# A change to a kernel

A Trainium2 kernel in Tile. Each change is traced through the code before it is run; then its result is given, and at the end why.

## The inputs

From the reference program:

~~~python
kernel_name = 'mk_gnn_ffn_d2_gnn_r8_e9f0b8'
~~~

The reference program's inputs, by name, type and shape:

~~~text
x: float32 [6250, 256]
src: int32 [100000]
dst: int32 [100000]
edge_weight: float32 [100000]
L0_gnn_W1: float32 [256, 256]
L0_gnn_al1: float32 [2, 128]
L0_gnn_ar1: float32 [2, 128]
L0_gnn_b1: float32 [2, 128]
L0_gnn_W2: float32 [256, 256]
L0_gnn_al2: float32 [1, 256]
L0_gnn_ar2: float32 [1, 256]
L0_gnn_b2: float32 [1, 256]
L0_ffn_Wg: float32 [256, 8]
L0_ffn_bg: float32 [8]
L0_ffn_W1: float32 [8, 256, 512]
L0_ffn_b1: float32 [8, 512]
L0_ffn_W2: float32 [8, 512, 256]
L0_ffn_b2: float32 [8, 256]
L1_gnn_W1: float32 [256, 256]
L1_gnn_b1: float32 [256]
L1_gnn_W2: float32 [256, 256]
L1_gnn_b2: float32 [256]
L1_gnn_gamma: float32 [256]
L1_gnn_beta: float32 [256]
L1_ffn_Wr: float32 [256, 8]
L1_ffn_br: float32 [8]
L1_ffn_W1: float32 [8, 256, 512]
L1_ffn_b1: float32 [8, 512]
L1_ffn_W2: float32 [8, 512, 256]
L1_ffn_b2: float32 [8, 256]
L1_ffn_gamma: float32 [256]
L1_ffn_beta: float32 [256]
~~~

## The kernel

This version passes the check below. Parts that the changes do not touch are left out, as marked.

~~~python
import math
from contextlib import ExitStack
import numpy as np
import concourse.bacc as bacc
import concourse.bass as bass
import concourse.bass_utils as bass_utils
import concourse.tile as tile
from concourse import mybir
from concourse._compat import with_exitstack
from concourse.masks import make_identity
F32 = mybir.dt.float32
BF16 = mybir.dt.bfloat16
# ... lines 13 to 15 left out
OP = mybir.AluOpType
# ... lines 17 to 22 left out
P = 128
NP = 125
D = 256
KD = D // P
CH = 17
G = CH * P
TB = 4
TG = 7
TL = 5
# ... lines 32 to 36 left out
def network(ctx: ExitStack, tc: tile.TileContext, a, out, n_nodes: int, n_edges: int):
    nc = tc.nc
    NT = a["x"].shape[0] // NP
    NE, _, F = a["L0_ffn_W1"].shape
    KF = F // P
# ... lines 42 to 46 left out
    const = ctx.enter_context(tc.tile_pool(name="const", bufs=1))
    dram = ctx.enter_context(tc.tile_pool(name="dram", bufs=1, space=DRAM))
    held = ctx.enter_context(tc.tile_pool(name="held", bufs=1))
# ... lines 50 to 67 left out
    pidx = const.tile([P, 1], F32, name="pidx")
# ... lines 69 to 75 left out
    some = held.tile([1, 1], I32, name="some")
# ... lines 77 to 97 left out
        nc.sync.dma_start(t, bass.AP(tensor=ap.tensor, offset=ap.offset, ap=[[0, P], [1, n]]))
        return t
    def edge_ranges():
        CW = -(-n_edges // P)
        with tc.tile_pool(name="rng", bufs=1) as pool, tc.tile_pool(
            name="rng_ps", bufs=2, space=PSUM
        ) as ps:
# ... lines 105 to 125 left out
            after = pool.tile([P, P], F32, name="after")
# ... lines 127 to 161 left out
            nc.vector.scalar_tensor_tensor(
                c(6), bad, float(n_edges), c(6), op0=OP.mult, op1=OP.add
# ... lines 164 to 169 left out
            nc.vector.tensor_scalar(
                more, jg, c(6), None, op0=OP.is_lt, op1=OP.add, accum_out=c(7)
# ... lines 172 to 175 left out
            nc.vector.tensor_scalar(c(14), c(13), -1.0, 1.0, op0=OP.mult, op1=OP.add)
            p = ps.tile([P, 512], F32, name="p")
            nc.tensor.matmul(
                p[:, :NT], c(14).to_broadcast([NT, P]), identf[:NT, :NT], start=True, stop=True
# ... lines 180 to 183 left out
            nc.vector.scalar_tensor_tensor(c(9), c(9), -float(G), c(5), op0=OP.mult, op1=OP.add)
# ... lines 185 to 198 left out
            nc.vector.tensor_scalar(kf, kf, pidx, None, op0=OP.is_le, op1=OP.add, accum_out=tq)
            nc.vector.scalar_tensor_tensor(c0_row, tq, -float(CH), pidx, op0=OP.mult, op1=OP.add)
            nc.vector.tensor_scalar(c0_row, c0_row, 0.0, None, op0=OP.is_equal)
# ... lines 202 to 205 left out
            for g in range(NG):
                nc.vector.tensor_scalar(
                    row_base[:, g : g + 1], tq, float(g * TG * NP), None, op0=OP.add
# ... lines 209 to 213 left out
            for w in range(0, IW, 512):
                step = pool.tile([NT, 512], F32, name="step", bufs=2)
                nc.vector.tensor_scalar(step, it[:, w : w + 512], cum, None, op0=OP.is_ge)
                p = ps.tile([P, 512], F32, name="p")
                nc.tensor.matmul(p[:1, :], ones[:NT, 0:1], step, start=True, stop=True)
# ... lines 219 to 222 left out
                nc.tensor.matmul(p[:1, :], c(11), step, start=True, stop=True)
# ... lines 224 to 236 left out
    def edge_lists():
        R = TG * CH
        with tc.tile_pool(name="lst", bufs=2) as pool, tc.tile_pool(
            name="lst_ps", bufs=2, space=PSUM
        ) as ps:
            for g in range(NG):
# ... lines 243 to 250 left out
                for j, off in enumerate(offs):
                    s = slice(j * CH, (j + 1) * CH)
                    nc.sync.dma_start(
                        raw[s], a["edges"][bass.ds(off, G), :].rearrange("(c p) k -> c p k", p=P)
                    )
                    nc.sync.dma_start(
                        wraw[s], a["edge_weight"][bass.ds(off, G), :].rearrange("(c p) k -> c (p k)", p=P)
                    )
                sf = pool.tile([R, P], F32, name="sf")
                nc.scalar.copy(sf[:rows], raw[:rows, :, 0])
# ... lines 261 to 266 left out
                nc.scalar.copy(db[:rows], df[:rows])
                nc.sync.dma_start(dl_d[t0 * CH : t0 * CH + rows, :], db[:rows])
                pt = ps.tile([P, 4, P], F32, name="pt")
                nc.tensor.matmul(
                    pt[:rows, 3, 0:1], prior[:rows, :rows], df[:rows, P - 1 : P], start=True, stop=True
                )
                for i, v in enumerate((sf, df, wraw)):
                    nc.tensor.transpose(pt[:, i, :rows], v[:rows], identf[:rows, :rows])
# ... lines 275 to 278 left out
                nc.vector.tensor_tensor(new[:rows, 0:1], df[:rows, 0:1], pt[:rows, 3, 0:1], OP.not_equal)
# ... lines 280 to 284 left out
                nc.vector.tensor_copy(src_all[:, s], pt[:, 0, :rows])
                nc.vector.tensor_copy(dl_all[:, s], pt[:, 1, :rows])
                nc.vector.tensor_scalar(w_all[:, s], pt[:, 2, :rows], 0.0, None, op0=OP.max)
# ... lines 288 to 291 left out
    def normalize(pool, outs, ins, keep=None):
        n, p = len(ins), ins[0].shape[0]
        mv = keep if keep is not None else pool.tile([P, TB, 2], F32, name="mv")
        for j, x in enumerate(ins):
            st = pool.tile([P, 6], F32, name="st", bufs=4)
            nc.vector.bn_stats(st[:p], x)
            nc.vector.bn_aggr(mv[:p, j, :], st[:p])
        nc.scalar.activation(mv[:p, :n, 1:2], mv[:p, :n, 1:2], AF.Sqrt, bias=eps[:p])
        nc.vector.reciprocal(mv[:p, :n, 1:2], mv[:p, :n, 1:2])
        for j, (o, x) in enumerate(zip(outs, ins)):
            nc.vector.tensor_scalar(
                o, x, mv[:p, j, 0:1], mv[:p, j, 1:2], op0=OP.subtract, op1=OP.mult
            )
    def transpose_to(xT, ps, ins, func=AF.Copy):
        n, q = len(ins), ins[0].shape[0]
        for k in range(KD):
            pt = ps.tile([P, TB, P], F32, name="pt")
            for j, x in enumerate(ins):
                nc.tensor.transpose(pt[:, j, :q], x[:, k * P : (k + 1) * P], identf[:q, :q])
            nc.scalar.activation(
                xT[:, k, : n * q].rearrange("p (j q) -> p j q", q=q), pt[:, :n, :q], func
# ... lines 313 to 315 left out
    def gat_weights(pool, W, al, ar, H):
# ... lines 317 to 319 left out
        for s, v in enumerate((al, ar)):
            vb = row_to_all(pool, v, f"vb{s}")
            for h in range(H):
                for k in range(KD):
                    pr = pool.tile([P, D], F32, name="pr", bufs=2)
                    nc.vector.tensor_mul(pr[:, :d], wl[:, k, h * d : (h + 1) * d], vb[:, h * d : (h + 1) * d])
                    nc.vector.tensor_reduce(
                        wl[:, k, D + s * H + h : D + s * H + h + 1], pr[:, :d], AX.X, OP.add
                    )
        return wl
    def cur_pools(st):
        return dict(
            rec=st.enter_context(tc.tile_pool(name="e_rec", bufs=1)),
# ... lines 333 to 339 left out
    def gather(pl, table, width, off, base):
        rec = pl["rec"].tile([P, CH, 2], I32, name="rec")
        nc.sync.dma_start(
            rec, a["edges"][bass.ds(off, G), :].rearrange("(p c) k -> p c k", c=CH)
        )
        dl = pl["rec"].tile([P, CH], F32, name="dl")
        nc.vector.tensor_scalar(dl, rec[:, :, 1], base, None, op0=OP.subtract)
        z = pl["z"].tile([P, CH, width], F32, name="z")
        for c in range(CH):
            nc.gpsimd.indirect_dma_start(
                out=z[:, c, :], out_offset=None, in_=table[:, :],
                in_offset=bass.IndirectOffsetOnAxis(ap=rec[:, c, 0:1], axis=0),
            )
        return dl, z
    def sums(pl, dl, weight, z, parts):
        pacc = pl["acc"].tile([P, 512], F32, name="pacc")
        for h, (lo, hi) in enumerate(parts):
            wt = pl["m"].tile([P, CH, P], F32, name="wt", bufs=1)
            for c in range(CH):
                nc.vector.tensor_scalar(
                    wt[:, c, :], iota, dl[:, c : c + 1], weight[:, c, h : h + 1],
                    op0=OP.is_equal, op1=OP.mult,
                )
            for c in range(CH):
                nc.tensor.matmul(
                    pacc[:, lo:hi], wt[:, c, :], z[:, c, lo:hi], start=(c == 0), stop=(c == CH - 1)
                )
        return pacc
    def attend(pl, table, H, off, base, er_t, m_old):
        d = D // H
        w = gat_width(H)
        dl, z = gather(pl, table, w + H, off, base)
        nb = pl["m"].tile([P, CH, P], BF16, name="nb")
        for c in range(CH):
            nc.vector.tensor_scalar(
                nb[:, c, :], iota_b, dl[:, c : c + 1], -BIG, op0=OP.not_equal, op1=OP.mult
            )
        own = pl["m"].tile([P, CH, P], F32, name="own")
        groups = [(c, min(4, CH - c)) for c in range(0, CH, 4)]
        mxp = pl["rec"].tile([P, H, len(groups)], F32, name="mxp")
        for g, (c0, n) in enumerate(groups):
# ... lines 381 to 383 left out
            nc.scalar.activation(
                own[:, c0 : c0 + n, :], po[:, :n, :], AF.Identity, bias=1.0, scale=1.0 / BIG
            )
        for h in range(H):
            for g, (c0, n) in enumerate(groups):
                pm = pl["mx"].tile([P, 4, P], F32, name="pm")
                for j in range(n):
                    c = c0 + j
                    nc.tensor.matmul(pm[:, j, :], nb[:, c, :], identb, start=True, stop=False)
                    nc.tensor.matmul(
                        pm[:, j, :], z[:, c, w + h : w + h + 1].to_broadcast([P, P]), identf,
# ... lines 395 to 399 left out
        nc.vector.tensor_reduce(sm[:, 0:H], mxp, AX.X, OP.max)
# ... lines 401 to 407 left out
        for c in range(CH):
            nc.tensor.matmul(pe[:, c, :], own[:, c, :], em, start=True, stop=True)
        ex = pl["rec"].tile([P, CH, H], F32, name="ex")
        nc.vector.tensor_add(ex, z[:, :, w : w + H], pe[:, :, 0:H])
        nc.vector.scalar_tensor_tensor(ex, ex, SLOPE, ex, op0=OP.mult, op1=OP.max)
        nc.vector.tensor_sub(ex, ex, pe[:, :, H:])
        nc.vector.tensor_scalar(ex, ex, 0.0, None, op0=OP.min)
        nc.scalar.activation(ex, ex, AF.Exp)
        pacc = sums(pl, dl, ex, z, [(h * (d + 1), (h + 1) * (d + 1)) for h in range(H)])
        return pacc, em[:, H:]
    def general(acc, block):
# ... lines 419 to 421 left out
        with tc.For_i(0, any_, 1):
            nc.sync.dma_start(
                acc[0 : NT * NP, :].rearrange("(t p) w -> p t w", p=NP),
                blank[:NP, 0:wa].unsqueeze(1).to_broadcast([NP, NT, wa]),
# ... lines 426 to 428 left out
        with tc.For_i(0, n, 1) as i:
            off = at_edge(item_off[0:1, bass.ds(i, 1)], "it is clamped")
            t = nc.values_load(item_tile[0:1, bass.ds(i, 1)], engines=[DVE, SP], min_val=0,
                               max_val=NT - 1, skip_runtime_bounds_check_because="it is clamped")
            block(off, bass.ds(t, 1))
    def load_sums(pool, acc, w):
        any_ = nc.values_load(some[0:1, 0:1], engines=[SP], min_val=0, max_val=1,
                              skip_runtime_bounds_check_because="it is 0 or 1")
        def load(t):
            old = pool.tile([P, TL, w], F32, name="old", bufs=2)
            at = nc.s_assert_within(NT * NP - any_ * ((NT - t) * NP), min_val=0, max_val=NT * NP)
            rows = acc[bass.ds(at, TL * NP + P - NP), 0:w]
            nc.sync.dma_start(
                old, bass.AP(tensor=rows.tensor, offset=rows.offset, ap=[[w, P], [NP * w, TL], [1, w]])
# ... lines 443 to 447 left out
    def gat_general(H, table, er, acc, m_all):
# ... lines 449 to 451 left out
        with ExitStack() as st:
            pl = cur_pools(st)
            def block(off, ts):
# ... lines 455 to 461 left out
                nc.scalar.activation(fade, fade, AF.Exp)
                old = pl["rec"].tile([P, w], F32, name="old")
                nc.sync.dma_start(old[:NP], sums_of(acc, ts, w))
                for h in range(H):
                    s = slice(h * (d + 1), (h + 1) * (d + 1))
                    nc.vector.scalar_tensor_tensor(
                        old[:NP, s], old[:NP, s], fade[:NP, h : h + 1], pacc[:NP, s], op0=OP.mult, op1=OP.add
# ... lines 469 to 472 left out
    def mean_general(table, acc):
        w = D + 1
        with ExitStack() as st:
            pl = cur_pools(st)
            def block(off, ts):
                cur = pl["rec"].tile([P, 1], F32, name="cur")
                nc.vector.tensor_copy(cur, tile_base[:, ts])
                dl, z = gather(pl, table, w, off, cur)
                wr = pl["rec"].tile([P, CH, 1], F32, name="wr")
                nc.sync.dma_start(
                    wr, a["edge_weight"][bass.ds(off, G), :].rearrange("(p c) k -> p c k", c=CH)
                )
                nc.vector.tensor_scalar(wr, wr, 0.0, None, op0=OP.max)
                pacc = sums(pl, dl, wr, z, [(0, w)])
# ... lines 487 to 497 left out
    def fetch(pool, table, width, t):
        z = pool.tile([P, CH, width], F32, name="z")
        for c in range(CH):
            i = t * CH + c
            nc.gpsimd.indirect_dma_start(
                out=z[:, c, :], out_offset=None, in_=table[:, :],
                in_offset=bass.IndirectOffsetOnAxis(ap=src_all[:, i : i + 1], axis=0),
            )
        return z
    def hot(oh, px, c0, c1):
        n = c1 - c0
        nc.vector.tensor_tensor(
            oh[:, c0:c1], iota_b[:, 0:NP].unsqueeze(1).to_broadcast([P, n, NP]),
            px[:, c0:c1].unsqueeze(2).to_broadcast([P, n, NP]), OP.is_equal,
        )
    def gat_edges(H, table, er, er_d, acc, after):
        d = D // H
        w = gat_width(H)
# ... lines 516 to 522 stand in the diff
            zp = st.enter_context(tc.tile_pool(name="z", bufs=4))
            big = st.enter_context(tc.tile_pool(name="big", bufs=2))
            sml = st.enter_context(tc.tile_pool(name="sml", bufs=3))
            ps = st.enter_context(tc.tile_pool(name="ps", bufs=2, space=PSUM))
# ... lines 527 to 532 stand in the diff
                nc.vector.memset(el, 0.0)
                slots.append(el)
            masks = []
            for i in range(2):
                m = one.tile([HR, TL, 3 * P + 1], BF16, name=f"mask{i}")
                nc.vector.memset(m, -BIG)
                masks.append(m)
            ek = one.tile([NP, NT, 3, H], BF16, name="ek")
            pieces(one, lambda i: ek[:, :, i, :], er[:NP], [NP, NT, H], "ekr")
            def prefetch(t):
                s = S[t]
                if t % TL == 0:
                    m = masks[t // TL % 2]
                    for h in range(H):
                        nc.sync.dma_start(
                            m[h * HW : h * HW + CH],
                            bass.AP(
                                tensor=run_d.tensor, offset=run_d.offset + t * G,
                                ap=[[P, CH], [G, TL], [1, 3 * P + 1]],
                            ),
                        )
                    s["olds"] = load_old(t)
                else:
                    s["olds"] = S[t - 1]["olds"]
                s["old"] = s["olds"][:NP, t % TL, :]
                s["mask"] = masks[t // TL % 2][:, t % TL, :]
                s["dr"] = dr = big.tile([P, CH * P], BF16, name="dr", bufs=3)
                nc.sync.dma_start(
                    dr, bass.AP(tensor=dl_d.tensor, offset=dl_d.offset + t * G, ap=[[0, P], [1, G]])
# ... lines 562 to 597 stand in the diff
                    nc.scalar.copy(wt, S[t]["oh"])
            def scores(t):
                s = S[t]
                el, er3 = slots[t % SLOTS], s["er3"]
# ... lines 602 to 607 stand in the diff
                E = sml.tile([HR, P], F32, name="E")
                nc.vector.tensor_reduce(E, er3.rearrange("r i e -> r e i"), AX.X, OP.add)
                f = sml.tile([HR, 3 * P], F32, name="f", bufs=2)
                nc.vector.tensor_tensor_scan(f, s["mask"][:, 0 : 3 * P], pt, -BIG, op0=OP.add, op1=OP.max)
                g = sml.tile([HR, 2 * P], F32, name="g", bufs=2)
                nc.vector.tensor_tensor_scan(
                    g[:, ::-1], s["mask"][:, 3 * P : P : -1], f[:, 3 * P - 1 : P - 1 : -1], -BIG,
                    op0=OP.add, op1=OP.max,
                )
                v = sml.tile([HR, 2, P], F32, name="v", bufs=2)
                nc.vector.tensor_add(v[:, 0], pt[:, P : 2 * P], E)
# ... lines 619 to 626 stand in the diff
            def scale(t):
                s = S[t]
                z, wt, pq = s["z"], s["wt"], s["pq"]
                for c0, c1 in halves:
                    n = c1 - c0
                    if H == 1:
                        nc.vector.tensor_tensor(
                            wt[:, c0:c1], s["oh"][:, c0:c1],
                            pq[:, L + c0 : L + c1].unsqueeze(2).to_broadcast([P, n, NP]), OP.mult,
                        )
                    else:
                        for h in range(H):
                            zz = z[:, c0:c1, h * (d + 1) : (h + 1) * (d + 1)]
                            x = pq[:, L + h * HW + c0 : L + h * HW + c1]
                            nc.vector.tensor_tensor(
                                zz, zz, x.unsqueeze(2).to_broadcast([P, n, d + 1]), OP.mult
                            )
            def add_up(t, c0, c1):
                if t < 0:
                    return
                s = S[t]
                if c0 == 0:
                    s["pacc"] = ps.tile([P, 512], F32, name="pacc", bufs=1)
                for c in range(c0, c1):
                    nc.tensor.matmul(
                        s["pacc"][:NP, 0:w], s["wt"][:, c, :], s["z"][:, c, 0:w],
                        start=(c == 0), stop=(c == CH - 1),
                    )
            def end(t):
                s = S[t]
                nc.vector.scalar_tensor_tensor(
                    s["old"], s["pacc"][:NP, 0:w], keep[:NP, t : t + 1], s["old"],
                    op0=OP.mult, op1=OP.add,
# ... lines 660 to 705 stand in the diff
            zp = st.enter_context(tc.tile_pool(name="z", bufs=3))
            big = st.enter_context(tc.tile_pool(name="big", bufs=2))
            sml = st.enter_context(tc.tile_pool(name="sml", bufs=3))
            ps = st.enter_context(tc.tile_pool(name="ps", bufs=2, space=PSUM))
            S = [dict() for _ in range(NT)]
            load_old = load_sums(sml, acc, w)
            def prefetch(t):
                s = S[t]
                s["z"] = fetch(zp, table, w, t)
                s["olds"] = load_old(t) if t % TL == 0 else S[t - 1]["olds"]
                s["old"] = s["olds"][:NP, t % TL, :]
                s["after"] = after(t, sml, ps)
            def near(t):
                px = ps.tile([P, 64], F32, name="px")
                nc.scalar.copy(px[:, 0:CH], dl_all[:, t * CH : (t + 1) * CH])
                nc.scalar.copy(px[:, 32 : 32 + CH], w_all[:, t * CH : (t + 1) * CH])
                oh = big.tile([P, CH, NP], BF16, name="oh")
                hot(oh, px, 0, CH)
                S[t]["wt"] = wt = big.tile([P, CH, NP], F32, name="wt")
                nc.vector.tensor_tensor(
                    wt, oh, px[:, 32 : 32 + CH].unsqueeze(2).to_broadcast([P, CH, NP]), OP.mult
                )
            with tc.manual_schedule():
                prefetch(0)
                prefetch(1)
                near(0)
                for t in range(NT + 1):
                    if t < NT:
                        s = S[t]
# ... lines 735 to 740 left out
                        if t + 1 < NT:
                            near(t + 1)
                        nc.vector.scalar_tensor_tensor(
                            s["old"], pacc[:NP, 0:w], keep[:NP, t : t + 1], s["old"], op0=OP.mult, op1=OP.add
                        )
                        s["after"][0](s["old"])
                    if t > 0:
                        S[t - 1]["after"][1]()
                        S[t - 1].clear()
# ... lines 750 to 752 left out
    lists = tc.alloc_tile_pool(name="lists", bufs=1, side="right")
    src_all = lists.tile([P, NT * CH], I32, name="src_all")
    dl_all = lists.tile([P, NT * CH], F32, name="dl_all")
# ... lines 756 to 768 left out
    with tc.tile_pool(name="g1w", bufs=1) as wpool, tc.tile_pool(name="g1", bufs=2) as work, tc.tile_pool(
        name="g1p", bufs=2, space=PSUM
    ) as ps:
# ... lines 772 to 774 left out
        for t0, n in blocks:
# ... lines 776 to 778 left out
            xT = work.tile([P, KD, TB * NP], F32, name="xT")
            transpose_to(xT, ps, [xb[:, j, :] for j in range(n)])
            rows = work.tile([NP, TB, D + 4], F32, name="rows")
            heads = rows[:, :, 0 : D + 2].rearrange("p j (h f) -> p j h f", h=2)
            for j in range(n):
                nc.vector.memset(heads[:, j, :, 0:1], 1.0)
                pz = ps.tile([P, 512], F32, name="pz")
                for k in range(KD):
                    nc.tensor.matmul(
                        pz[:NP, : D + 4], xT[:, k, j * NP : (j + 1) * NP], wl[:, k, :],
                        start=(k == 0), stop=(k == KD - 1),
                    )
                nc.scalar.copy(
                    heads[:, j, :, 1:], pz[:NP, 0:D].rearrange("p (h f) -> p h f", h=2)
                )
                nc.vector.tensor_copy(rows[:, j, D + 2 :], pz[:NP, D : D + 2])
                nc.vector.tensor_copy(er1[:NP, t0 + j, :], pz[:NP, D + 2 : D + 4])
# ... lines 796 to 800 left out
        for v, k in ((er1_d, 6), (er2_d, 3)):
            nc.sync.dma_start(
                v[:, :, CH:, :].rearrange("t k c e -> t k (c e)"),
                none.unsqueeze(1).to_broadcast([NT, k, 2 * P]),
            )
        nc.sync.dma_start(x2_d[NT * NP :, :], blank[: P - NP, 0:D])
        for v in (sums1, sums2, sums3):
            nc.sync.dma_start(
                v[NT * NP : (NT + TL) * NP, :].rearrange("(j p) w -> p j w", p=NP),
                blank[:NP, 0 : v.shape[1]].unsqueeze(1).to_broadcast([NP, TL, v.shape[1]]),
# ... lines 811 to 813 left out
    with tc.tile_pool(name="g2w", bufs=1) as wpool:
# ... lines 815 to 819 left out
        def after1(t, sums, sml, ps):
# ... lines 821 to 826 left out
            for h in range(2):
                f = slice(h * d, (h + 1) * d)
                nc.vector.scalar_tensor_tensor(
                    hb[:, f], v[:, h, 1:], rs[:, h : h + 1], b1[:NP, f], op0=OP.mult, op1=OP.add
                )
            hT = sml.tile([P, KD, NP], F32, name="hT")
            def turn():
                pz = ps.tile([P, 512], F32, name="pz")
                pt = pz[:, 0 : KD * NP].rearrange("p (k q) -> p k q", k=KD)
                for k in range(KD):
                    nc.tensor.transpose(pt[:, k, :], hb[:, k * P : (k + 1) * P], identf[:NP, :NP])
                nc.scalar.activation(hT, pt, AF.Relu)
            def table_rows():
                pz = ps.tile([P, 512], F32, name="pz")
                for k in range(KD):
                    nc.tensor.matmul(
                        pz[:NP, : D + 2], hT[:, k, :], wl[:, k, :], start=(k == 0), stop=(k == KD - 1)
                    )
                r = out_rows[t // TL % 2]
                nc.scalar.copy(r[:, t % TL, 1:], pz[:NP, 0 : D + 2])
                if t % TL == TL - 1:
                    t0 = t + 1 - TL
                    to = table2[t0 * NP : (t + 1) * NP, :].rearrange("(j p) w -> p j w", p=NP)
# ... lines 850 to 856 stand in the diff
    EC = -(-N // P) + 1
    NC = 512
    MB = 2 * N // P + NE
    assert NE * EC + NE <= NC and MB <= P
    xn_d = dram.tile([N, D], F32, name="xn_d")
    y_d = dram.tile([2 * N + NC * P, D], F32, name="y_d")
    mix = tc.alloc_tile_pool(name="mix", bufs=1, side="right")
    nc.sync.dma_start(y_d[2 * N : 2 * N + P - NP, :], blank[: P - NP, 0:D])
    free = mix.tile([P, NE], F32, name="free")
    nc.vector.tensor_scalar(free, iota[:, :NE], float(EC * P), None, op0=OP.mult)
    with tc.tile_pool(name="g3w", bufs=1) as wpool, tc.tile_pool(name="g3p", bufs=1, space=PSUM) as ps_l:
# ... lines 868 to 873 left out
        nc.vector.tensor_scalar(less, iota, pidx, None, op0=OP.is_gt)
        col_i = wpool.tile([P, NE * EC], I32, name="col_i")
        nc.gpsimd.iota(col_i, pattern=[[P, NE * EC]], base=0, channel_multiplier=0)
        col_f = wpool.tile([P, NE * EC], F32, name="col_f")
# ... lines 878 to 882 left out
        listed = ps_l.tile([P, 512], F32, name="listed")
        batch = {}
        def after2(t, sums, sml, ps):
            if t % TL == 0:
                xb = sml.tile([NP, TL, D], F32, name="xb", bufs=2)
                nc.sync.dma_start(xb, x_in[:, t : t + TL, :])
                nc.vector.tensor_add(xb, xb, gb2[:NP].unsqueeze(1).to_broadcast([NP, TL, D]))
                batch[t // TL] = xb, sml.tile([NP, TL, D], F32, name="xn", bufs=2)
            xs, xns = batch[t // TL]
            x2, xn = xs[:, t % TL, :], xns[:, t % TL, :]
# ... lines 893 to 903 stand in the diff
                mv = sml.tile([NP, 2], F32, name="mv", bufs=2)
# ... lines 905 to 910 stand in the diff
                    rows = slice((t + 1 - TL) * NP, (t + 1) * NP)
                    for to, v in ((x2_d, xs), (xn_d, xns)):
                        to = to[rows, :].rearrange("(j p) d -> p j d", p=NP)
# ... lines 914 to 926 stand in the diff
                gs = sml.tile([NP, NE], F32, name="gs", bufs=2)
                nc.scalar.copy(gs, pg)
                top = sml.tile([NP, 8], F32, name="top", bufs=2)
                nc.vector.max(top, gs)
                at = sml.tile([NP, 8], U32, name="at", bufs=2)
                nc.vector.max_index(at, top, gs)
                e2 = sml.tile([NP, 2], F32, name="e2", bufs=2)
                nc.vector.tensor_copy(e2, at[:, 0:2])
                nc.vector.tensor_tensor(
                    pick[:, 0:2, :], iota[:NP, :NE].unsqueeze(1).to_broadcast([NP, 2, NE]),
                    e2.unsqueeze(2).to_broadcast([NP, 2, NE]), OP.is_equal,
# ... lines 938 to 944 stand in the diff
                nc.vector.tensor_add(at_row, free[:NP], pr[:NP, 0:NE])
                pos = sml.tile([NP, 2], F32, name="pos", bufs=2)
                for s in range(2):
                    nc.vector.scalar_tensor_tensor(
                        pick[:, s, :], pick[:, s, :], 1.0, at_row, op0=OP.mult, op1=OP.mult,
                        accum_out=pos[:, s : s + 1],
                    )
                nc.vector.tensor_add(free, free, pr[:, NE:])
                within = sml.tile([NP, 2], I32, name="within", bufs=2)
                nc.vector.tensor_copy(within, pos)
                nc.vector.tensor_single_scalar(within, within, P - 1, OP.bitwise_and)
                nc.vector.tensor_sub(pos, pos, within)
                nc.vector.tensor_tensor(
                    low, iota[:NP].unsqueeze(1).to_broadcast([NP, 2, P]),
                    within.unsqueeze(2).to_broadcast([NP, 2, P]), OP.is_equal,
                )
                for s in range(2):
                    nc.vector.tensor_scalar(
                        high[:, s, :], col_f[:NP], pos[:, s : s + 1], node[:NP, s, t : t + 1],
                        op0=OP.is_equal, op1=OP.mult,
                    )
# ... lines 966 to 975 stand in the diff
        nc.vector.tensor_copy(found[:, 0 : NE * EC], listed[:, 0 : NE * EC])
    with tc.tile_pool(name="f1w", bufs=1) as wpool, tc.tile_pool(name="f1x", bufs=3) as work, tc.tile_pool(
        name="f1p", bufs=2, space=PSUM
    ) as ps:
        w1 = wpool.tile([P, NE, KD, F], F32, name="w1")
        w2 = wpool.tile([P, NE, KF, D], F32, name="w2")
        for e in range(NE):
            nc.sync.dma_start(w1[:, e], a["L0_ffn_W1"][e].rearrange("(k p) f -> p k f", p=P))
            nc.scalar.dma_start(w2[:, e], a["L0_ffn_W2"][e].rearrange("(k p) f -> p k f", p=P))
# ... lines 985 to 988 left out
        own = wpool.tile([P, NC], F32, name="own")
        nc.vector.tensor_copy(own, own_i)
# ... lines 991 to 993 left out
        nc.vector.tensor_mul(own, own, lone)
        nc.vector.scalar_tensor_tensor(rows[:, :, 1], found, -1.0, own, op0=OP.add, op1=OP.add)
        nc.vector.tensor_scalar(lone, found, N + 0.5, float(N), op0=OP.is_gt, op1=OP.mult)
        nc.vector.tensor_sub(found, found, lone)
        nc.vector.tensor_scalar(rows[:, :, 0], found, -1.0, 0.0, op0=OP.add, op1=OP.max)
        upto = wpool.tile([P, P], F32, name="upto")
        nc.vector.tensor_scalar(upto, iota, pidx, None, op0=OP.is_ge)
        after = wpool.tile([P, P], F32, name="after")
# ... lines 1002 to 1006 left out
            p = ps.tile([P, 512], F32, name="py")
# ... lines 1008 to 1011 left out
        nc.vector.tensor_scalar(c(1), pidx[:NE], float(EC * P), None, op0=OP.mult)
        nc.vector.tensor_sub(c(0), c(0), c(1))
        jr_i = wpool.tile([NE, EC], I32, name="jr_i")
        nc.gpsimd.iota(jr_i, pattern=[[P, EC]], base=0, channel_multiplier=0)
        jr = wpool.tile([NE, EC], F32, name="jr")
        nc.vector.tensor_copy(jr, jr_i)
        nc.vector.tensor_scalar(
            jr, jr, c(0), None, op0=OP.is_lt, op1=OP.add, accum_out=c(2)
        )
        to_col(3, upto[:NE, :NE], c(2))
        nc.vector.tensor_scalar(c(1), pidx[:NE], float(EC), None, op0=OP.mult)
# ... lines 1023 to 1025 left out
        nc.vector.tensor_scalar(c(6), c(3), -1.0, float(NE * EC), op0=OP.mult, op1=OP.add)
        nc.vector.scalar_tensor_tensor(
            c(5), c(6), identf[:NE, NE - 1 : NE], c(5), op0=OP.mult, op1=OP.add
        )
        nc.vector.tensor_sub(c(5), c(5), c(4))
        step = wpool.tile([NE, P], F32, name="step")
        nc.vector.tensor_scalar(step, iota[:NE, :], c(3), None, op0=OP.is_ge)
        p = ps.tile([P, 512], F32, name="py")
        nc.tensor.matmul(p[:1, :P], ones[:NE, 0:1], step, start=True, stop=True)
        blk_e = wpool.tile([1, P], I32, name="blk_e")
        nc.vector.tensor_scalar(blk_e, p[:1, :P], float(NE - 1), None, op0=OP.min)
        p = ps.tile([P, 512], F32, name="py")
        nc.tensor.matmul(p[:1, :P], c(5), step, start=True, stop=True)
# ... lines 1039 to 1041 left out
        def collect(b):
# ... lines 1043 to 1048 left out
            nc.vector.tensor_copy(r, rows[:, bass.ds(at, 1), :].rearrange("p o k -> p (o k)"))
            v["x"] = x = work.tile([P, D], F32, name="x", bufs=6)
            nc.gpsimd.indirect_dma_start(
                out=x, out_offset=None, in_=xn_d[:, :],
                in_offset=bass.IndirectOffsetOnAxis(ap=r[:, 0:1], axis=0),
            )
        def turn(b):
# ... lines 1056 to 1058 left out
            pt = ps.tile([P, KD, P], F32, name="pt")
            for k in range(KD):
                nc.tensor.transpose(pt[:, k, :], v["x"][:, k * P : (k + 1) * P], identf)
            v["xT"] = xT = work.tile([P, KD, P], F32, name="xT")
            nc.vector.tensor_copy(xT, pt)
            e = nc.values_load(blk_e[0:1, b : b + 1], engines=[PE, DVE], min_val=0, max_val=NE - 1,
                               skip_runtime_bounds_check_because="it is clamped")
            v["one"] = one = bass.ds(e, 1)
        def first(b):
# ... lines 1068 to 1071 left out
            for k in range(KD):
                nc.tensor.matmul(
                    ph, v["xT"][:, k, :], w1[:, v["one"], k, :].rearrange("p o f -> p (o f)"),
# ... lines 1075 to 1079 left out
        def turn_back(b):
# ... lines 1081 to 1083 left out
            pq = ps.tile([P, KF, P], F32, name="pq")
            for f in range(KF):
                nc.tensor.transpose(pq[:, f, :], v["h"][:, f * P : (f + 1) * P], identf)
            v["hT"] = hT = work.tile([P, KF, P], F32, name="hT")
            nc.scalar.copy(hT, pq)
        def second(b):
# ... lines 1090 to 1092 left out
            py = ps.tile([P, 512], F32, name="py")
# ... lines 1094 to 1100 left out
            i = nc.gpsimd.indirect_dma_start(
                out=y_d[:, :], out_offset=bass.IndirectOffsetOnAxis(ap=v["rows"][:, 1:2], axis=0),
# ... lines 1103 to 1106 left out
            v.clear()
        for b in range(4):
            collect(b)
        turn(0)
        for b in range(MB + 2):
            collect(b + 4)
            turn(b + 1)
# ... lines 1114 to 1118 left out
    with tc.tile_pool(name="f1c", bufs=2) as work:
        for t0 in range(0, NT, TL):
            lo, hi = t0 * NP, (t0 + TL) * NP
            v = []
            for name, src, r0 in (("x2", x2_d, lo), ("ya", y_d, lo), ("yb", y_d, N + lo)):
                v.append(work.tile([P, TL, D], F32, name=name, bufs=3))
                nc.sync.dma_start(
                    v[-1], bass.AP(tensor=src.tensor, offset=src.offset + r0 * D, ap=[[D, P], [NP * D, TL], [1, D]])
# ... lines 1127 to 1132 left out
            mv = mv3[:, t0 : t0 + TL, :]
            st = work.tile([NP, TL, 6], F32, name="st")
            for j in range(TL):
                nc.vector.bn_stats(st[:, j, :], x3[:, j, :])
                nc.vector.bn_aggr(mv[:, j, :], st[:, j, :])
            rstd = work.tile([NP, TL, 1], F32, name="rstd")
            nc.scalar.activation(mv[:, :, 1:2], mv[:, :, 1:2], AF.Sqrt, bias=eps[:NP])
            nc.vector.reciprocal(rstd, mv[:, :, 1:2])
            for j in range(TL):
                nc.vector.tensor_scalar(
                    rows[:, j, 0:D], x3[:, j, :], mv[:, j, 0:1], rstd[:, j, :], op0=OP.subtract, op1=OP.mult
                )
            to = table3[lo:hi, :].rearrange("(j p) w -> p j w", p=NP)
# ... lines 1146 to 1151 left out
    with tc.tile_pool(name="f2w", bufs=1) as wpool:
# ... lines 1153 to 1159 left out
        with tc.tile_pool(name="f2p", bufs=1, space=PSUM) as ps:
            pt = ps.tile([P, P], F32, name="pt")
            nc.tensor.transpose(pt[:, :KD], b1r, identf[:KD, :KD])
            nc.vector.tensor_copy(b1, pt[:, :KD])
# ... lines 1164 to 1167 left out
        def after3(t, sml, ps):
# ... lines 1169 to 1172 left out
            def network(sums):
# ... lines 1174 to 1178 left out
                pt = ps.tile([P, KD, P], F32, name="pt", bufs=1)
                for k in range(KD):
                    nc.tensor.transpose(pt[:, k, :NP], ag[:, k * P : (k + 1) * P], identf[:NP, :NP])
                aT = sml.tile([P, KD, NP], F32, name="aT")
                nc.scalar.copy(aT, pt[:, :, :NP])
# ... lines 1184 to 1192 left out
                py = ps.tile([P, 512], F32, name="py", bufs=1)
# ... lines 1194 to 1200 left out
                mv = sml.tile([NP, 1, 2], F32, name="mv1")
                normalize(sml, [yb], [yb], keep=mv)
                nc.vector.tensor_mul(yb, yb, gamma[:NP])
                nc.vector.scalar_tensor_tensor(yb, yb, mv3[:, t, 0:1], beta[:NP], op0=OP.add, op1=OP.add)
                nc.vector.scalar_tensor_tensor(
                    yb, x4[:, 0:D], mv3[:, t, 1:2], yb, op0=OP.mult, op1=OP.add
                )
                nc.sync.dma_start(x5_d[rows, :], yb)
                mv = sml.tile([NP, 1, 2], F32, name="mv2")
                normalize(sml, [x6], [yb], keep=mv)
                nc.sync.dma_start(x6_d[rows, :], x6)
            def turn():
                pt = ps.tile([P, KD, P], F32, name="pt", bufs=1)
                for k in range(KD):
                    nc.tensor.transpose(pt[:, k, :NP], x6[:, k * P : (k + 1) * P], identf[:NP, :NP])
                nc.scalar.copy(x6T[:, :, rows], pt[:, :, :NP])
                real = min((t + 1) * NP, n_nodes)
                nc.vector.tensor_reduce(colsum[:, :, t : t + 1], x6T[:, :, t * NP : real], AX.X, OP.add)
            return network, turn
        mean_edges(table3, sums3, after3)
    lists.release()
    with tc.tile_pool(name="f3w", bufs=1) as wpool, tc.tile_pool(name="f3", bufs=2) as work, tc.tile_pool(
        name="f3p", bufs=2, space=PSUM
    ) as ps, tc.tile_pool(name="f3h", bufs=3, space=PSUM) as ps_h:
# ... lines 1225 to 1231 left out
        nc.vector.tensor_reduce(mean, colsum, AX.X, OP.add)
        nc.vector.tensor_scalar(mean, mean, 1.0 / n_nodes, None, op0=OP.mult)
        py = ps.tile([P, 512], F32, name="py")
# ... lines 1235 to 1238 left out
        def softmax(v, n, name):
            m = wpool.tile([1, 2], F32, name=name)
            nc.vector.tensor_reduce(m[:, 0:1], v, AX.X, OP.max)
            nc.vector.tensor_scalar(v, v, m[:, 0:1], None, op0=OP.subtract)
            nc.scalar.activation(v, v, AF.Exp)
            nc.vector.tensor_reduce(m[:, 1:2], v, AX.X, OP.add)
# ... lines 1245 to 1254 left out
        nc.vector.tensor_scalar(load, load, capacity, -1.0, op0=OP.mult, op1=OP.add)
        nc.vector.tensor_mul(load, load, over)
        nc.vector.tensor_scalar(load, load, 1.0, None, op0=OP.add)
# ... lines 1258 to 1261 left out
        at = wpool.tile([1, 8], U32, name="at")
        nc.vector.max_index(at, top, lg)
        gate = wpool.tile([1, 2], F32, name="gate")
        nc.vector.tensor_copy(gate, top[:, 0:2])
        softmax(gate, 2, "sm3")
        py = ps.tile([P, 512], F32, name="py")
        nc.tensor.matmul(py[:, :2], ones[0:1, :], gate, start=True, stop=True)
# ... lines 1269 to 1275 left out
        for s in range(2):
            e = nc.values_load(ati[0:1, s : s + 1], engines=[SP], min_val=0, max_val=NE - 1,
                               skip_runtime_bounds_check_because="it is the index of one of NE values")
            one = bass.ds(e, 1)
# ... lines 1280 to 1284 left out
            pt = ps.tile([P, 512], F32, name="py")
            nc.tensor.transpose(pt[:, :KF], b1r, identf[:KF, :KF])
            nc.vector.tensor_copy(b1[:, s * KF : (s + 1) * KF], pt[:, :KF])
            nc.vector.tensor_scalar(w2[:, s], w2[:, s], gates[:, s : s + 1], None, op0=OP.mult)
            nc.vector.tensor_scalar(b2[:, s], b2[:, s], gate[:, s : s + 1], None, op0=OP.mult)
        nc.vector.tensor_add(b2[:, 0], b2[:, 0], b2[:, 1])
        n_pad = NT * NP
        for c0 in range(0, n_pad, TB * P):
# ... lines 1293 to 1311 left out
                py = ps.tile([P, 512], F32, name="py")
# ... lines 1313 to 1319 left out
            for q in sorted({q for _, q in parts}):
                own = [yb[:q, j, :] for j, r in parts if r == q]
                normalize(work, own, own)
            for j, q in parts:
# ... lines 1324 to 1326 left out
                lo = c0 + j * P
                q = min(q, n_nodes - lo)
                if q > 0:
                    nc.sync.dma_start(out[lo : lo + q, :], yb[:q, j, :])
# ... lines 1331 to 1353 left out
~~~

## The check

Each version is built for the chip and then run in the instruction-level simulator with its race detector on. The run must end, and the outputs must be finite and agree with the reference within bounds. A version can fail by a data race, a semaphore race, a deadlock, NaN or inf, wrong values, a read of memory that it has not written, or a refusal by the build. The simulator fills memory that was never written with NaN and refuses most reads of bytes that still belong to an earlier tile. Tile gives a tile its slot at its first write; tiles of one tag take their slots in the order in which the code first writes them, while other ready work may be reordered; a deadlock over slots is found when the kernel is built.

## Change 1, to the kernel above

~~~diff
--- before.py
+++ after.py
@@ -516,7 +516,7 @@
         HW = CH + 2
         HR = H * HW - 2
         SLOTS = 3
-        X, L = 4 * P - 64, 3 * P
+        X, L = 128, 3 * P
         halves = ((0, 9), (9, CH))
         with ExitStack() as st:
             one = st.enter_context(tc.tile_pool(name="one", bufs=1))
@@ -527,6 +527,8 @@
             ps_e = st.enter_context(tc.tile_pool(name="ps_e", bufs=1, space=PSUM))
             S = [dict() for _ in range(NT)]
             load_old = load_sums(sml, acc, w)
+            px = ps_e.tile([P, 512], F32, name="px")
+            nc.vector.tensor_copy(px[:, X : X + 1], pidx)
             slots = []
             for i in range(SLOTS):
                 el = one.tile([P, H * HW], F32, name=f"el{i}")
@@ -562,36 +564,39 @@
                 )
             def far(t):
                 s = S[t]
-                s["pq"] = pq = ps.tile([P, 512], F32, name="pq")
-                nc.scalar.copy(pq[:, X : X + CH], dl_all[:, t * CH : (t + 1) * CH])
-                nc.scalar.copy(pq[:NP, X + CH : X + CH + 1], pidx[:NP])
-                own = big.tile([NP, CH * P], BF16, name="own")
+                s["dl"] = dl = px[:, t % SLOTS * 32 : t % SLOTS * 32 + CH]
+                nc.scalar.copy(dl, dl_all[:, t * CH : (t + 1) * CH])
+                s["own"] = own = big.tile([NP, CH * P], BF16, name="own")
                 nc.vector.tensor_tensor(
-                    own, s["dr"][:NP], pq[:NP, X + CH : X + CH + 1].to_broadcast([NP, CH * P]), OP.is_equal
-                )
-                e6 = sml.tile([3 * H, CH * P], BF16, name="e6", bufs=2)
-                for lo, hi in ((0, 1536), (1536, CH * P)):
-                    pe = ps_e.tile([3 * H, 1536], F32, name="pe")
-                    for c in range(lo, hi, 512):
-                        n = min(512, hi - c)
-                        nc.tensor.matmul(
-                            pe[:, c - lo : c - lo + n], ek[:, t].rearrange("p i h -> p (i h)"),
-                            own[:, c : c + n], start=True, stop=True,
-                        )
-                    nc.scalar.copy(e6[:, lo:hi], pe[:, 0 : hi - lo])
-                nc.sync.dma_start(er_d[t, :, 0:CH, :].rearrange("k c e -> k (c e)"), e6)
-                s["er3"] = er3 = sml.tile([HR, 3, P], BF16, name="er3")
-                nc.sync.dma_start(
-                    er3,
-                    bass.AP(
-                        tensor=er_d.tensor, offset=er_d.offset + t * 3 * H * HW * P,
-                        ap=[[P, HR], [H * HW * P, 3], [1, P]],
-                    ),
-                )
+                    own, s["dr"][:NP], px[:NP, X : X + 1].to_broadcast([NP, CH * P]), OP.is_equal
+                )
+                s["e6"] = sml.tile([3 * H, CH * P], BF16, name="e6", bufs=1)
+            def far_rows(t, lo, hi):
+                if t >= NT:
+                    return
+                s = S[t]
+                pe = ps_e.tile([3 * H, 1536], F32, name="pe")
+                for c in range(lo, hi, 512):
+                    n = min(512, hi - c)
+                    nc.tensor.matmul(
+                        pe[:, c - lo : c - lo + n], ek[:, t].rearrange("p i h -> p (i h)"),
+                        s["own"][:, c : c + n], start=True, stop=True,
+                    )
+                nc.scalar.copy(s["e6"][:, lo:hi], pe[:, 0 : hi - lo])
+                if hi == CH * P:
+                    nc.sync.dma_start(er_d[t, :, 0:CH, :].rearrange("k c e -> k (c e)"), s["e6"])
+                    s["er3"] = er3 = sml.tile([HR, 3, P], BF16, name="er3")
+                    nc.sync.dma_start(
+                        er3,
+                        bass.AP(
+                            tensor=er_d.tensor, offset=er_d.offset + t * 3 * H * HW * P,
+                            ap=[[P, HR], [H * HW * P, 3], [1, P]],
+                        ),
+                    )
             def near(t):
                 s = S[t]
                 s["oh"] = oh = big.tile([P, CH, NP], BF16, name="oh")
-                hot(oh, s["pq"][:, X : X + CH], 0, CH)
+                hot(oh, s["dl"], 0, CH)
             def cast(t):
                 S[t]["wt"] = wt = big.tile([P, CH, NP], F32, name="wt")
                 if H > 1:
@@ -602,6 +607,7 @@
                 nc.scalar.copy(
                     el.rearrange("p (h c) -> p c h", h=H)[:, 1 : 1 + CH, :], s["z"][:, :, w : w + H]
                 )
+                s["pq"] = ps.tile([P, 512], F32, name="pq", bufs=1)
                 pt = s["pq"][:HR, 0 : 3 * P]
                 for i in range(3):
                     nc.tensor.transpose(pt[:, i * P : (i + 1) * P], el[:, i : i + HR], identf)
@@ -619,8 +625,10 @@
                 nc.vector.tensor_add(v[:, 1], g[:, 0:P], E)
                 nc.vector.scalar_tensor_tensor(v, v, SLOPE, v, op0=OP.mult, op1=OP.max)
                 nc.vector.tensor_sub(v[:, 0], v[:, 0], v[:, 1])
-                s["ex"] = ex = sml.tile([HR, P], F32, name="ex")
-                nc.scalar.activation(ex, v[:, 0], AF.Exp)
+                s["v"] = v
+            def expo(t):
+                S[t]["ex"] = ex = sml.tile([HR, P], F32, name="ex")
+                nc.scalar.activation(ex, S[t]["v"][:, 0], AF.Exp)
             def back(t):
                 s = S[t]
                 nc.tensor.transpose(s["pq"][:, L : L + HR], s["ex"], identf[:HR, :HR])
@@ -660,46 +668,55 @@
                 )
                 s["after"] = after(t, s["old"], sml, ps)
             def step(t, i):
+                t -= (2, 2, 3, 4, 5, 6)[i]
                 if 0 <= t < NT and S[t]["after"][i]:
                     S[t]["after"][i]()
             with tc.manual_schedule():
                 for t in range(3):
                     S[t]["z"] = fetch(zp, table, w + H, t)
                     prefetch(t)
-                far(0)
+                for t in range(2):
+                    far(t)
+                    far_rows(t, 0, 1536)
+                    far_rows(t, 1536, CH * P)
                 near(0)
-                far(1)
-                for t in range(NT + 2):
+                for t in range(NT + 6):
                     here = t < NT
                     p = t - 1 if t <= NT else -1
                     if t + 3 < NT:
                         prefetch(t + 3)
+                    if t + 2 < NT:
+                        far(t + 2)
+                    if here:
+                        scores(t)
+                    add_up(p, 0, 4)
+                    far_rows(t + 2, 0, 1536)
+                    if here:
+                        expo(t)
+                    step(t, 0)
+                    add_up(p, 4, 8)
+                    far_rows(t + 2, 1536, CH * P)
+                    step(t, 5)
+                    step(t, 2)
+                    add_up(p, 8, 11)
+                    if here:
+                        back(t)
+                    if t + 1 < NT:
+                        near(t + 1)
+                    step(t, 1)
+                    step(t, 3)
+                    add_up(p, 11, 14)
+                    step(t, 4)
                     if here:
                         cast(t)
-                        scores(t)
-                    step(t - 2, 0)
-                    add_up(p, 0, 4)
-                    step(t - 2, 1)
-                    add_up(p, 4, 8)
-                    if here:
-                        back(t)
-                    step(t - 2, 2)
-                    add_up(p, 8, 12)
-                    if t + 1 < NT:
-                        near(t + 1)
-                    step(t - 2, 3)
-                    add_up(p, 12, CH)
-                    if here:
                         scale(t)
-                    step(t - 2, 4)
+                    add_up(p, 14, CH)
                     if 0 <= p:
                         end(p)
-                    if t + 2 < NT:
-                        far(t + 2)
                     if t + 3 < NT:
                         S[t + 3]["z"] = fetch(zp, table, w + H, t + 3)
-                    if 0 <= t - 2:
-                        S[t - 2].clear()
+                    if 0 <= t - 6:
+                        S[t - 6].clear()
     def mean_edges(table, acc, after):
         w = D + 1
         with ExitStack() as st:
@@ -850,7 +867,7 @@
                     for q in (slice(0, 112), slice(112, NP)):
                         nc.sync.dma_start(to[q], r[q, :, 0 : D + 2])
                     nc.scalar.copy(er2[:NP, t0 : t + 1, :], r[:, :, D + 2 :])
-            return turn, None, table_rows, None, None
+            return turn, None, table_rows, None, None, None
         gat_edges(2, table1, er1, er1_d, sums1, after1)
     gat_general(1, table2, er2, sums2, m_all)
     N = NT * NP
@@ -893,11 +910,7 @@
             rs = sml.tile([NP, 1], F32, name="rs")
             nc.vector.tensor_scalar(rs, sums[:, 0:1], 1e-30, None, op0=OP.max)
             nc.vector.reciprocal(rs, rs)
-            xT = sml.tile([P, KD, NP], F32, name="xT", bufs=2)
-            pick = sml.tile([NP, 3, NE], F32, name="pick", bufs=2)
-            low = sml.tile([NP, 2, P], F32, name="low", bufs=2)
-            high = sml.tile([NP, 2, NE * EC], F32, name="high", bufs=1)
-            pz = []
+            own = {}
             def add():
                 nc.vector.scalar_tensor_tensor(x2, sums[:, 1:], rs, x2, op0=OP.mult, op1=OP.add)
                 st = sml.tile([NP, 6], F32, name="st", bufs=2)
@@ -905,6 +918,9 @@
                 nc.vector.bn_stats(st, x2)
                 nc.vector.bn_aggr(mv, st)
                 nc.scalar.activation(mv[:, 1:2], mv[:, 1:2], AF.Sqrt, bias=eps[:NP])
+                own["mv"] = mv
+            def norm():
+                mv = own["mv"]
                 nc.vector.reciprocal(mv[:, 1:2], mv[:, 1:2])
                 nc.vector.tensor_scalar(xn, x2, mv[:, 0:1], mv[:, 1:2], op0=OP.subtract, op1=OP.mult)
                 if t % TL == TL - 1:
@@ -914,13 +930,16 @@
                         for q in (slice(0, 112), slice(112, NP)):
                             nc.sync.dma_start(to[q], v[q])
             def turn():
-                pz.append(ps.tile([P, 512], F32, name="pz", bufs=1))
-                pt = pz[0][:, 0 : KD * NP].rearrange("p (k q) -> p k q", k=KD)
+                pz = ps.tile([P, 512], F32, name="pz", bufs=1)
+                pt = pz[:, 0 : KD * NP].rearrange("p (k q) -> p k q", k=KD)
+                own["xT"] = xT = sml.tile([P, KD, NP], F32, name="xT", bufs=2)
                 for k in range(KD):
                     nc.tensor.transpose(pt[:, k, :], xn[:, k * P : (k + 1) * P], identf[:NP, :NP])
                 nc.scalar.copy(xT, pt)
             def gate():
-                pg = pz[0][:NP, 256 : 256 + NE]
+                xT = own["xT"]
+                own["pick"] = pick = sml.tile([NP, 3, NE], F32, name="pick", bufs=2)
+                pg = ps.tile([P, 512], F32, name="pz", bufs=1)[:NP, 0:NE]
                 for k in range(KD):
                     nc.tensor.matmul(pg, xT[:, k, :], wg[:, k, :], start=(k == 0), stop=False)
                 nc.tensor.matmul(pg, ones[0:1, :NP], bg, start=False, stop=True)
@@ -938,7 +957,10 @@
                 )
                 nc.vector.tensor_add(pick[:, 2, :], pick[:, 0, :], pick[:, 1, :])
             def rank():
-                pr = pz[0][:, 272 : 272 + 2 * NE]
+                pick = own["pick"]
+                own["low"] = low = sml.tile([NP, 2, P], F32, name="low", bufs=2)
+                own["high"] = high = sml.tile([NP, 2, NE * EC], F32, name="high", bufs=2)
+                pr = ps.tile([P, 512], F32, name="pz", bufs=1)[:, 0 : 2 * NE]
                 nc.tensor.matmul(pr[:NP, 0:NE], less[:NP, :NP], pick[:, 2, :], start=True, stop=True)
                 nc.tensor.matmul(pr[:, NE:], ones[:NP, :], pick[:, 2, :], start=True, stop=True)
                 at_row = sml.tile([NP, NE], F32, name="at_row", bufs=2)
@@ -966,10 +988,10 @@
             def enter():
                 for s in range(2):
                     nc.tensor.matmul(
-                        listed[:, 0 : NE * EC], low[:, s, :], high[:, s, :],
+                        listed[:, 0 : NE * EC], own["low"][:, s, :], own["high"][:, s, :],
                         start=(t + s == 0), stop=(t + s == NT),
                     )
-            return add, turn, gate, rank, enter
+            return add, norm, turn, gate, rank, enter
         gat_edges(1, table2, er2, er2_d, sums2, after2)
         found = mix.tile([P, NC], F32, name="found")
         nc.vector.memset(found[:, NE * EC :], 0.0)
~~~

### Trace

1. The hunks in order.
 - X becomes 128; L stays 384.
 - `px` is a new PSUM tile in `ps_e`; column 128 is written from `pidx`.
 - `far` keeps the `dl` copy (now into `px`) and `own`. `e6` goes from 2 buffers to 1. The matmuls, copies and DMAs move to `far_rows(t, lo, hi)`. `near` reads `s["dl"]`.
 - `pq` is created in `scores` with bufs=1.
 - The exponential moves to `expo`, reading `s["v"]`.
 - `step` gains delays (2,2,3,4,5,6). The loop runs NT+6 trips in a new order, and the clear is at t-6.
 - `after1` returns six entries.
 - `after2` is split into add, norm, turn, gate, rank, enter. Handles pass through `own`, `pz` is taken three times, and `high` gets 2 buffers.

2. PSUM space, 8 banks.
 - H=2 call: `pq` 1, `pacc` 1, `pz` 2 (pool default), `px` 1, `pe` 3 (1536 fp32 = 6144 bytes). The sum is 8.
 - H=1 call: `pq` 1, `pacc` 1, `pz` 1, `px` 1, `pe` 3, plus `listed` 1 in `ps_l`. The sum is 8 again. The old version had `pq` 2 in place of `pq` 1 and `px` 1, so any unseen `ps_l` tile would have overflowed there too.

3. SBUF space. `e6` gives back 17*128*2 = 4352 bytes. The second `high` costs 2*NE*EC*4 bytes; `assert NE * EC + NE <= NC` with NC=512 keeps that below 4096. The net change is a reduction, and no other tile grows.

4. `px` contents. Slots are `t % 3 * 32`, so columns 0-16, 32-48 and 64-80; column 128 is clear of them. Does a slot get overwritten before `near` reads it?
 - Trip T writes slot (T+2)%3, last held by tile T-1, which `near(T-1)` read in trip T-2.
 - The prologue writes tiles 0 and 1; `near(0)` reads slot 0. Trip 0 writes tile 2 in slot 2, then `near(1)` reads slot 1.
 - `own` reads column 128 on partitions 0-124, all written by the DVE copy, which is fp32 and thus a legal PSUM write width. It is the only PSUM input of that instruction, and `hot` likewise has one.

5. Bank conflict on `px`: ScalarE writes `dl` while VectorE may be reading another slot of the same bank. The Trainium skill's PSUM page says that even disjoint columns of one bank and quadrant collide between engines. Here both accesses are to one tile, and same-bank accesses of two engines within a tensor are serialised by the framework, so a wait exists. The cost is time only.

6. The `far_rows` chain. Call (0,1536) does three matmuls of 512, and call (1536,2176) does 512 then 128. Both copies land in `e6` before the DMA at `hi == CH * P`. In trip T+1 the first copy into `e6` reuses the single slot; its previous readers are the er_d DMA of trip T, which is earlier in code, so the wait points backward. `own` has 2 buffers and is last read in its own trip. `dr` has 3: `prefetch(T+3)` takes the slot of dr(T), read by `far(T)` in trip T-2.

7. `er3` has 3 buffers. Trip T loads er3(T+2) into the slot of er3(T-1), read by `scores(T-1)` in trip T-1. Trip 0 uses er3(0) from the prologue, trip 2 the one made in trip 0. Near the end `far_rows` returns for t>=NT and `far` is guarded, so no missing key is touched. The store to er_d[t] precedes the load of the same rows; the dependency is on the DRAM tile.

8. `pq` with one buffer. In trip T: `scores` transposes into 0-383, the first scan and add read them; `back` writes 384 to 384+HR; `scale` reads columns up to L+36 for H=2 (HR=36) or L+17 for H=1 (HR=17). The last read is `scale(T)`, before `scores(T+1)`. `ex` is written by `expo` before `back`, and `v` (2 buffers) is written in `scores` and read in `expo` of the same trip.

9. `oh`, `wt`, `z`. `near(T+1)` now precedes `cast(T)`. Does it destroy oh(T)? `big` has 2 buffers: oh(T+1) takes oh(T-1), last read in trip T-1 by `cast` or `scale`. wt(T) takes wt(T-2), last read by `add_up` in trip T-1. `fetch(T+3)` takes z(T-1) of four slots after `add_up(p, 14, CH)`. The chunks 0-4, 4-8, 8-11, 11-14, 14-17 cover all 17 once, start at c=0 and stop at 16. `pacc` has its own bank, so transposes elsewhere do not clear its bits.

10. Delays and keys. `S[t]["after"]` is set in `end` during trip t+1; the earliest step runs in trip t+2. The last, index 5, reaches NT-1 at trip NT+5, the last of NT+6 trips. The clear of T-6 stands after `step(t, 5)`. Both callbacks return six entries.

11. `old` has 2 buffers. Block b+2 is loaded by `prefetch(5b+10)` in trip 5b+7. Block b's last user is `add` of tile 5b+4, in trip 5b+6. The margin is one trip and the release is earlier in code, so no slot cycle arises here.

12. `after1`: `turn` writes hT(t) in trip t+2, `table_rows` reads it in t+3. In trip T hT(T-2) is written before hT(T-3) is read, needing two slots; `sml` has 3. `hb` is written in trip t+1 and read in t+2. `out_rows` of block b is not reused until block b+2.

13. `after2`, trip T order: add(T-2), enter(T-6), turn(T-3), norm(T-2), gate(T-4), rank(T-5).
 - norm(T-3) ran in trip T-1, so `turn` finds its `xn`. `mv` is written and read inside one trip.
 - xT(T-3) replaces xT(T-5), read by gate in T-1. pick(T-4) replaces pick(T-6), read by rank in T-1. low/high(T-5) replace those of T-7, read by enter in T-1.
 - Each `pz` use ends inside its function: copy to `xT`, copy to `gs`, and in rank the add into `free`. One buffer suffices.
 - `xb` of block b is last read in trip 5b+6 and `xn` in trip 5b+7; block b+2 starts in 5b+11. `rs` lives two trips in 3 slots.

14. Order-dependent state: `free` is updated by rank in tile order, and `listed` by enter in tile order, with start only at t+s=0 and stop only at t+s=NT. Rank's two matmuls write disjoint columns, each complete with start and stop, so a cleared bit loses nothing.

15. Weighing: no access found lacks a writer, a slot or an order. The riskiest new access is the shared `px` bank, with ScalarE writing one slot between VectorE reads; the slot arithmetic modulo 3 and the same-tensor bank ordering close it. Next is single-buffered `pq`, closed by `scale(t)` preceding `scores(t+1)`. The forecast is a pass.

Verdict before the run: it passes the check (chance of passing: 86 in 100).

### Result

The version passed the check. It also gave the right result on a Trainium2 chip.

## Why change 1 passed

A near version deadlocked:

~~~text
DeadlockException: Deadlock detected!
Tile pq_2232 (needed by I-2233, InstTensorCopy from kernel.py::566) is waiting for a slot of tag 'pq' (without tag= or offset=, a tile's tag is its name) of pool 'ps' (bufs=2); all of that tag's slots are held by pq_2192, pq_2210.
Tile z_2400 (needed by I-2403, InstDMACopy from kernel.py::502) is waiting for a slot of tag 'z' (without tag= or offset=, a tile's tag is its name) of pool 'z' (bufs=4); all of that tag's slots are held by z_2026, z_2084, z_2138, z_2276.
If the tiles on a line above must be live at the same time, raise bufs= for their tag or give some of them another tag.
  line 1370, in kernel: with tile.TileContext(nc) as tc:
~~~

From that version to this one:

~~~diff
--- before.py
+++ after.py
@@ -517,5 +517,5 @@
         HR = H * HW - 2
         SLOTS = 3
-        X, L = 4 * P - 64, 3 * P
+        X, L = 128, 3 * P
         halves = ((0, 9), (9, CH))
         with ExitStack() as st:
@@ -528,4 +528,6 @@
             S = [dict() for _ in range(NT)]
             load_old = load_sums(sml, acc, w)
+            px = ps_e.tile([P, 512], F32, name="px")
+            nc.vector.tensor_copy(px[:, X : X + 1], pidx)
             slots = []
             for i in range(SLOTS):
@@ -563,10 +565,9 @@
             def far(t):
                 s = S[t]
-                s["pq"] = pq = ps.tile([P, 512], F32, name="pq")
-                nc.scalar.copy(pq[:, X : X + CH], dl_all[:, t * CH : (t + 1) * CH])
-                nc.scalar.copy(pq[:NP, X + CH : X + CH + 1], pidx[:NP])
+                s["dl"] = dl = px[:, t % SLOTS * 32 : t % SLOTS * 32 + CH]
+                nc.scalar.copy(dl, dl_all[:, t * CH : (t + 1) * CH])
                 s["own"] = own = big.tile([NP, CH * P], BF16, name="own")
                 nc.vector.tensor_tensor(
-                    own, s["dr"][:NP], pq[:NP, X + CH : X + CH + 1].to_broadcast([NP, CH * P]), OP.is_equal
+                    own, s["dr"][:NP], px[:NP, X : X + 1].to_broadcast([NP, CH * P]), OP.is_equal
                 )
                 s["e6"] = sml.tile([3 * H, CH * P], BF16, name="e6", bufs=1)
@@ -596,5 +597,5 @@
                 s = S[t]
                 s["oh"] = oh = big.tile([P, CH, NP], BF16, name="oh")
-                hot(oh, s["pq"][:, X : X + CH], 0, CH)
+                hot(oh, s["dl"], 0, CH)
             def cast(t):
                 S[t]["wt"] = wt = big.tile([P, CH, NP], F32, name="wt")
@@ -607,4 +608,5 @@
                     el.rearrange("p (h c) -> p c h", h=H)[:, 1 : 1 + CH, :], s["z"][:, :, w : w + H]
                 )
+                s["pq"] = ps.tile([P, 512], F32, name="pq", bufs=1)
                 pt = s["pq"][:HR, 0 : 3 * P]
                 for i in range(3):
~~~

The place most easily broken is PSUM slot turnover under `tc.manual_schedule()`, because `far(t + 2)` now runs ahead of `scores(t)`, `back(t)` and `scale(t)`. In the near version `far` took the tile: `s["pq"] = pq = ps.tile([P, 512], F32, name="pq")`, with two buffers. The prologue gives tiles 0 and 1 both slots. In trip 0 `far(2)` needs a third, but the slot of tile 0 is freed only after `scale(0)`, which stands later in the fixed order. The message shows this: `pq_2232`, needed by I-2233, an `InstTensorCopy`, waits while `pq_2192` and `pq_2210` hold both slots. The `z_2400` wait is likely a consequence, since `z` slots free only after later `add_up` calls.

Here the long-lived columns sit in one permanent tile `px`, at `t % SLOTS * 32`, so `far` asks for no PSUM slot. `pq` is taken in `scores` with `bufs=1`, and its last reader, `scale(t)`, precedes `scores(t + 1)`. Slot (T+2)%3 of `px` last held tile T-1, read by `near(T-1)` in trip T-2. PSUM stays at 8 banks.

The deciding rule is that a tile needs a free slot at its first write, as the stated check says, and that the release of that slot must not depend on work that stands later than this write in the fixed order of its engine; the message shows which tiles held the slots. The passing version also ran correctly on the chip.

The trace in hindsight. The forecast was right. Step 8 decided it, by placing the last read of `pq` in `scale(T)` before `scores(T+1)`; step 4 closed the `px` slots that replaced the long-lived part of `pq`, and step 2 the 8 banks in both calls. Step 12 rested partly on left-out lines: the allocations of `hb` and `out_rows` are not printed. The pass settles for this build that no slot cycle exists and that the two-engine use of `px` is ordered; the chip result agrees.

To carry over. When a stage is moved ahead of the current tile's work in a manually scheduled pipeline, count for each tag it first writes how many tiles are live at that point, and check that the last reader of the slot's earlier tile stands before it. Small values that must live longer can sit in one permanent tile if their column reuse is traced the same way.
